# Rework of the recurrence's level loop: decay doubling moved from Pool to Vector, level-step order on Vector, placement of the context projections, and the PSUM bank of the first half's output

A Trainium2 kernel in raw Bass, reviewed for correctness before it was run.

## The reference

~~~python
import numpy as np
import jax
import jax.numpy as jnp
def _softmax(x, axis=-1):
    return jax.nn.softmax(x, axis=axis)
def _gelu(x):
    return jax.nn.gelu(x, approximate=True)
def _silu(x):
    return jax.nn.silu(x)
def _sigmoid(x):
    return jax.nn.sigmoid(x)
def _layernorm(x, axis=-1, eps=1e-05):
    m = jnp.mean(x, axis=axis, keepdims=True)
    v = jnp.var(x, axis=axis, keepdims=True)
    return (x - m) / jnp.sqrt(v + eps)
def _scatter_add(tgt, idx, src, axis=0):
    return tgt.at[idx].add(src)
def _segment_sum(src, seg, n):
    return jax.ops.segment_sum(src, seg, n)
kernel_name = 'mk_decoder_postln_d1_seqx_r8_448005'
def setup_inputs(seed: int=0):
    np.random.seed(seed)
    _w = jnp.asarray
    def _rec_inputs():
        import jax
        import jax.numpy as jnp
        _rk = jax.random.key(seed)
        x = -0.0002928 + 1 * jax.random.normal(jax.random.fold_in(_rk, 1), (16, 64, 128), jnp.float32)
        _lenS = 64 - jax.random.randint(jax.random.fold_in(_rk, 7), (16,), 0, max(1, 64 // 4) + 1, jnp.int32)
        _lenS2 = 64 - jax.random.randint(jax.random.fold_in(_rk, 8), (16,), 0, max(1, 64 // 4) + 1, jnp.int32)
        _ctx_1024P = jax.random.normal(jax.random.fold_in(_rk, 11), (16, 16, 128), jnp.float32)
        _ctx_1024c = jax.random.dirichlet(jax.random.fold_in(_rk, 511), 0.3 * jnp.ones((16,), jnp.float32), (16, 64))
        _ctx_1024t = jnp.einsum('bsk,bkd->bsd', _ctx_1024c, _ctx_1024P)
        _ctx_1024t = _ctx_1024t * jax.lax.rsqrt(jnp.mean(jnp.square(_ctx_1024t)) + 1e-12) * 0.953939
        ctx_1024 = 4.13588e-05 + 0.999923 * (_ctx_1024t + 0.3 * jax.random.normal(jax.random.fold_in(_rk, 611), (16, 64, 128), jnp.float32))
        _validS = jnp.arange(64)[None, :] < _lenS[:, None]
        _validS2 = jnp.arange(64)[None, :] < _lenS2[:, None]
        _causal = jnp.tril(jnp.ones((64, 64), dtype=bool))
        mask_BxS2_bk0 = jnp.logical_not(jnp.broadcast_to(_validS2[:, :], (16, 64)))
        return (x, ctx_1024, mask_BxS2_bk0)
    x, ctx_1024, mask_BxS2_bk0 = _rec_inputs()
    def _L0_attn_setup():
        import jax, jax.numpy as jnp
        import numpy as np
        from jax import lax
        B, T, H = (4, 128, 128)
        NH, KD, VD = (4, 64, 128)
        DK, DV = (KD // NH, VD // NH)
        R, R5, G = (32, 160, 64)
        EPS = 1e-05
        def _forward(h, x_proj_mu, xl_w1, xl_w2, xl_b2, x_out_w, x_bias, r_w, w_w1, w_w2, w_b, k_w, v_w, g_w, bonus, gn_weight, gn_bias, o_w):
            B_, T_, H_ = h.shape
            shifted = jnp.pad(h, ((0, 0), (1, 0), (0, 0)))[:, :T_]
            delta = shifted - h
            x_lerp = h + delta * x_proj_mu
            x0 = jnp.tanh(x_lerp @ xl_w1.T) @ xl_w2.T + xl_b2
            x1 = jnp.tanh(x0).reshape(B_, T_, 5, R)
            x2 = jnp.einsum('btnr,hnr->btnh', x1, x_out_w.reshape(H_, 5, R))
            mus = x2 + x_bias
            r_mu, w_mu, k_mu, v_mu, g_mu = (mus[:, :, i] for i in range(5))
            r = (h + delta * r_mu) @ r_w.T
            w_in = h + delta * w_mu
            w = jnp.tanh(w_in @ w_w1.T) @ w_w2.T + w_b
            k = (h + delta * k_mu) @ k_w.T
            v = (h + delta * v_mu) @ v_w.T
            g = (h + delta * g_mu) @ g_w.T
            r = r.reshape(B_, T_, NH, DK)
            k = k.reshape(B_, T_, NH, DK)
            v = v.reshape(B_, T_, NH, DV)
            wd = jnp.exp(-jnp.exp(w.reshape(B_, T_, NH, DK)))
            def step(S, xs):
                r_t, k_t, v_t, w_t = xs
                o_t = jnp.einsum('bhk,bhkv->bhv', r_t, S) + jnp.sum(r_t * bonus * k_t, -1, keepdims=True) * v_t
                S = S * w_t[..., None] + k_t[..., None] * v_t[..., None, :]
                return (S, o_t)
            xs = tuple((jnp.swapaxes(a, 0, 1) for a in (r, k, v, wd)))
            S0 = jnp.zeros((B_, NH, DK, DV), jnp.float32)
            _, oT = lax.scan(step, S0, xs)
            o = jnp.swapaxes(oT, 0, 1)
            mean = o.mean(-1, keepdims=True)
            var = o.var(-1, keepdims=True)
            o = ((o - mean) * lax.rsqrt(var + EPS)).reshape(B_, T_, VD)
            o = (o * gn_weight + gn_bias) * jax.nn.silu(g)
            return o @ o_w.T
        key = jax.random.key(seed)
        ks = jax.random.split(key, 20)
        n = lambda k, s, sc=0.02: jax.random.normal(k, s, dtype=jnp.float32) * sc
        return {'hidden_states': jax.random.normal(ks[0], (B, T, H), dtype=jnp.float32), 'x_proj_mu': n(ks[1], (H,), 0.1), 'xl_w1': n(ks[2], (R, H)), 'xl_w2': n(ks[3], (R5, R)), 'xl_b2': jnp.zeros((R5,), jnp.float32), 'x_out_w': n(ks[4], (H, R5)), 'x_bias': n(ks[5], (5, H), 0.1), 'r_w': n(ks[6], (KD, H)), 'w_w1': n(ks[7], (G, H)), 'w_w2': n(ks[8], (KD, G)), 'w_b': n(ks[9], (KD,), 0.1), 'k_w': n(ks[10], (KD, H)), 'v_w': n(ks[11], (VD, H)), 'g_w': n(ks[12], (VD, H)), 'bonus': n(ks[13], (NH, DK), 0.1), 'gn_weight': jnp.ones((VD,), jnp.float32), 'gn_bias': jnp.zeros((VD,), jnp.float32), 'o_w': n(ks[14], (H, VD))}
    _L0_attn_all = _L0_attn_setup()
    _L0_attn_in = {k: v for k, v in _L0_attn_all.items() if k in ('x_proj_mu', 'xl_w1', 'xl_w2', 'xl_b2', 'x_out_w', 'x_bias', 'r_w', 'w_w1', 'w_w2', 'w_b', 'k_w', 'v_w', 'g_w', 'bonus', 'gn_weight', 'gn_bias', 'o_w')}
    del _L0_attn_all
    def _L0_xattn_setup():
        import jax, jax.numpy as jnp
        import numpy as np
        D_MODEL = 128
        N_HEAD = 16
        D_H = D_MODEL // N_HEAD
        key = jax.random.key(seed)
        ks = jax.random.split(key, 12)
        B, LQ, LK = (4, 128, 256)
        s = 1.0 / np.sqrt(D_MODEL)
        inp = {'q_input': jax.random.normal(ks[0], (B, LQ, D_MODEL), jnp.float32), 'kv_input': jax.random.normal(ks[1], (B, LK, D_MODEL), jnp.float32), 'key_padding_mask': jax.random.randint(ks[2], (B, LK), 0, 2) > 0, 'W_Q': jax.random.normal(ks[3], (D_MODEL, D_MODEL), jnp.float32) * s, 'b_Q': jnp.zeros((D_MODEL,), jnp.float32), 'W_K': jax.random.normal(ks[4], (D_MODEL, D_MODEL), jnp.float32) * s, 'b_K': jnp.zeros((D_MODEL,), jnp.float32), 'W_V': jax.random.normal(ks[5], (D_MODEL, D_MODEL), jnp.float32) * s, 'b_V': jnp.zeros((D_MODEL,), jnp.float32), 'W_O': jax.random.normal(ks[6], (D_MODEL, D_MODEL), jnp.float32) * s, 'b_O': jnp.zeros((D_MODEL,), jnp.float32)}
        return inp
    _L0_xattn_all = _L0_xattn_setup()
    _L0_xattn_in = {k: v for k, v in _L0_xattn_all.items() if k in ('W_Q', 'b_Q', 'W_K', 'b_K', 'W_V', 'b_V', 'W_O', 'b_O')}
    del _L0_xattn_all
    def _L0_ffn_setup():
        import jax, jax.numpy as jnp
        import numpy as np
        import math
        B, S, D = (4, 256, 128)
        E, DFF = (16, 256)
        CAP_FACTOR = 2.0
        ROUTER_HIDDEN = 128
        CAPACITY = int(math.ceil(S * CAP_FACTOR / E))
        key = jax.random.key(seed)
        ks = jax.random.split(key, 6)
        def uinit(k, shape, fan_in):
            bound = math.sqrt(3.0) * math.sqrt(1.0 / 3.0) / math.sqrt(fan_in)
            return jax.random.uniform(k, shape, jnp.float32, -bound, bound)
        return {'hidden_states': jax.random.normal(ks[0], (B, S, D), jnp.float32), 'router_w1': jax.random.normal(ks[1], (D, ROUTER_HIDDEN), jnp.float32) / math.sqrt(D), 'router_w2': jax.random.normal(ks[2], (ROUTER_HIDDEN, E), jnp.float32) / math.sqrt(ROUTER_HIDDEN), 'w1': uinit(ks[3], (E, D, DFF), D), 'w2': uinit(ks[4], (E, D, DFF), D), 'w3': uinit(ks[5], (E, DFF, D), DFF)}
    _L0_ffn_all = _L0_ffn_setup()
    _L0_ffn_in = {k: v for k, v in _L0_ffn_all.items() if k in ('router_w1', 'router_w2', 'w1', 'w2', 'w3')}
    del _L0_ffn_all
    return {'x': x, 'ctx_1024': ctx_1024, 'mask_BxS2_bk0': mask_BxS2_bk0, 'L0_attn_x_proj_mu': _L0_attn_in['x_proj_mu'], 'L0_attn_xl_w1': _L0_attn_in['xl_w1'], 'L0_attn_xl_w2': _L0_attn_in['xl_w2'], 'L0_attn_xl_b2': _L0_attn_in['xl_b2'], 'L0_attn_x_out_w': _L0_attn_in['x_out_w'], 'L0_attn_x_bias': _L0_attn_in['x_bias'], 'L0_attn_r_w': _L0_attn_in['r_w'], 'L0_attn_w_w1': _L0_attn_in['w_w1'], 'L0_attn_w_w2': _L0_attn_in['w_w2'], 'L0_attn_w_b': _L0_attn_in['w_b'], 'L0_attn_k_w': _L0_attn_in['k_w'], 'L0_attn_v_w': _L0_attn_in['v_w'], 'L0_attn_g_w': _L0_attn_in['g_w'], 'L0_attn_bonus': _L0_attn_in['bonus'], 'L0_attn_gn_weight': _L0_attn_in['gn_weight'], 'L0_attn_gn_bias': _L0_attn_in['gn_bias'], 'L0_attn_o_w': _L0_attn_in['o_w'], 'L0_xattn_W_Q': _L0_xattn_in['W_Q'], 'L0_xattn_b_Q': _L0_xattn_in['b_Q'], 'L0_xattn_W_K': _L0_xattn_in['W_K'], 'L0_xattn_b_K': _L0_xattn_in['b_K'], 'L0_xattn_W_V': _L0_xattn_in['W_V'], 'L0_xattn_b_V': _L0_xattn_in['b_V'], 'L0_xattn_W_O': _L0_xattn_in['W_O'], 'L0_xattn_b_O': _L0_xattn_in['b_O'], 'L0_ffn_router_w1': _L0_ffn_in['router_w1'], 'L0_ffn_router_w2': _L0_ffn_in['router_w2'], 'L0_ffn_w1': _L0_ffn_in['w1'], 'L0_ffn_w2': _L0_ffn_in['w2'], 'L0_ffn_w3': _L0_ffn_in['w3']}
def reference(x, ctx_1024, mask_BxS2_bk0, L0_attn_x_proj_mu, L0_attn_xl_w1, L0_attn_xl_w2, L0_attn_xl_b2, L0_attn_x_out_w, L0_attn_x_bias, L0_attn_r_w, L0_attn_w_w1, L0_attn_w_w2, L0_attn_w_b, L0_attn_k_w, L0_attn_v_w, L0_attn_g_w, L0_attn_bonus, L0_attn_gn_weight, L0_attn_gn_bias, L0_attn_o_w, L0_xattn_W_Q, L0_xattn_b_Q, L0_xattn_W_K, L0_xattn_b_K, L0_xattn_W_V, L0_xattn_b_V, L0_xattn_W_O, L0_xattn_b_O, L0_ffn_router_w1, L0_ffn_router_w2, L0_ffn_w1, L0_ffn_w2, L0_ffn_w3):
    import jax
    import jax.numpy as jnp
    def _L0_attn_ref(hidden_states, x_proj_mu, xl_w1, xl_w2, xl_b2, x_out_w, x_bias, r_w, w_w1, w_w2, w_b, k_w, v_w, g_w, bonus, gn_weight, gn_bias, o_w):
        import jax, jax.numpy as jnp
        import numpy as np
        from jax import lax
        B, T, H = (4, 128, 128)
        NH, KD, VD = (4, 64, 128)
        DK, DV = (KD // NH, VD // NH)
        R, R5, G = (32, 160, 64)
        EPS = 1e-05
        def _forward(h, x_proj_mu, xl_w1, xl_w2, xl_b2, x_out_w, x_bias, r_w, w_w1, w_w2, w_b, k_w, v_w, g_w, bonus, gn_weight, gn_bias, o_w):
            B_, T_, H_ = h.shape
            shifted = jnp.pad(h, ((0, 0), (1, 0), (0, 0)))[:, :T_]
            delta = shifted - h
            x_lerp = h + delta * x_proj_mu
            x0 = jnp.tanh(x_lerp @ xl_w1.T) @ xl_w2.T + xl_b2
            x1 = jnp.tanh(x0).reshape(B_, T_, 5, R)
            x2 = jnp.einsum('btnr,hnr->btnh', x1, x_out_w.reshape(H_, 5, R))
            mus = x2 + x_bias
            r_mu, w_mu, k_mu, v_mu, g_mu = (mus[:, :, i] for i in range(5))
            r = (h + delta * r_mu) @ r_w.T
            w_in = h + delta * w_mu
            w = jnp.tanh(w_in @ w_w1.T) @ w_w2.T + w_b
            k = (h + delta * k_mu) @ k_w.T
            v = (h + delta * v_mu) @ v_w.T
            g = (h + delta * g_mu) @ g_w.T
            r = r.reshape(B_, T_, NH, DK)
            k = k.reshape(B_, T_, NH, DK)
            v = v.reshape(B_, T_, NH, DV)
            wd = jnp.exp(-jnp.exp(w.reshape(B_, T_, NH, DK)))
            def step(S, xs):
                r_t, k_t, v_t, w_t = xs
                o_t = jnp.einsum('bhk,bhkv->bhv', r_t, S) + jnp.sum(r_t * bonus * k_t, -1, keepdims=True) * v_t
                S = S * w_t[..., None] + k_t[..., None] * v_t[..., None, :]
                return (S, o_t)
            xs = tuple((jnp.swapaxes(a, 0, 1) for a in (r, k, v, wd)))
            S0 = jnp.zeros((B_, NH, DK, DV), jnp.float32)
            _, oT = lax.scan(step, S0, xs)
            o = jnp.swapaxes(oT, 0, 1)
            mean = o.mean(-1, keepdims=True)
            var = o.var(-1, keepdims=True)
            o = ((o - mean) * lax.rsqrt(var + EPS)).reshape(B_, T_, VD)
            o = (o * gn_weight + gn_bias) * jax.nn.silu(g)
            return o @ o_w.T
        return _forward(hidden_states, x_proj_mu, xl_w1, xl_w2, xl_b2, x_out_w, x_bias, r_w, w_w1, w_w2, w_b, k_w, v_w, g_w, bonus, gn_weight, gn_bias, o_w)
    def _L0_xattn_ref(q_input, kv_input, key_padding_mask, W_Q, b_Q, W_K, b_K, W_V, b_V, W_O, b_O):
        import jax, jax.numpy as jnp
        import numpy as np
        D_MODEL = 128
        N_HEAD = 16
        D_H = D_MODEL // N_HEAD
        B, LQ, _ = q_input.shape
        LK = kv_input.shape[1]
        q = q_input @ W_Q + b_Q
        k = kv_input @ W_K + b_K
        v = kv_input @ W_V + b_V
        q = q.reshape(B, LQ, N_HEAD, D_H).transpose(0, 2, 1, 3)
        k = k.reshape(B, LK, N_HEAD, D_H).transpose(0, 2, 1, 3)
        v = v.reshape(B, LK, N_HEAD, D_H).transpose(0, 2, 1, 3)
        sim = jnp.einsum('bhqd,bhkd->bhqk', q, k) / jnp.sqrt(jnp.float32(D_H))
        neg_inf = jnp.finfo(sim.dtype).min
        mask = key_padding_mask[:, None, None, :]
        sim = jnp.where(mask, neg_inf, sim)
        attn = jax.nn.softmax(sim, axis=-1)
        out = jnp.einsum('bhqk,bhkd->bhqd', attn, v)
        out = out.transpose(0, 2, 1, 3).reshape(B, LQ, D_MODEL)
        return out @ W_O + b_O
    def _L0_ffn_ref(hidden_states, router_w1, router_w2, w1, w2, w3):
        import jax, jax.numpy as jnp
        import numpy as np
        import math
        B, S, D = (4, 256, 128)
        E, DFF = (16, 256)
        CAP_FACTOR = 2.0
        ROUTER_HIDDEN = 128
        CAPACITY = int(math.ceil(S * CAP_FACTOR / E))
        b, s, d = hidden_states.shape
        e = w1.shape[0]
        cap = CAPACITY
        router_logits = jax.nn.silu(hidden_states @ router_w1) @ router_w2
        expert_probs = jax.nn.softmax(router_logits.transpose(0, 2, 1), axis=-1)
        expert_weights, token_indices = jax.lax.top_k(expert_probs, cap)
        expert_weights = expert_weights / (expert_weights.sum(-1, keepdims=True) + 1e-09)
        expert_inputs = jax.vmap(lambda h, i: h[i])(hidden_states, token_indices)
        gate = jax.nn.silu(jnp.einsum('becd,edf->becf', expert_inputs, w1))
        value = jnp.einsum('becd,edf->becf', expert_inputs, w2)
        expert_out = jnp.einsum('becf,efd->becd', gate * value, w3)
        weighted = expert_out * expert_weights[..., None]
        def combine(idx, vals):
            return jnp.zeros((s, d), vals.dtype).at[idx.reshape(-1)].add(vals.reshape(-1, d))
        output = jax.vmap(combine)(token_indices, weighted)
        return output
    x = _layernorm(x + _L0_attn_ref(x, L0_attn_x_proj_mu, L0_attn_xl_w1, L0_attn_xl_w2, L0_attn_xl_b2, L0_attn_x_out_w, L0_attn_x_bias, L0_attn_r_w, L0_attn_w_w1, L0_attn_w_w2, L0_attn_w_b, L0_attn_k_w, L0_attn_v_w, L0_attn_g_w, L0_attn_bonus, L0_attn_gn_weight, L0_attn_gn_bias, L0_attn_o_w), axis=-1)
    x = _layernorm(x + _L0_xattn_ref(x, ctx_1024, mask_BxS2_bk0, L0_xattn_W_Q, L0_xattn_b_Q, L0_xattn_W_K, L0_xattn_b_K, L0_xattn_W_V, L0_xattn_b_V, L0_xattn_W_O, L0_xattn_b_O), axis=-1)
    x = _layernorm(x + _L0_ffn_ref(x, L0_ffn_router_w1, L0_ffn_router_w2, L0_ffn_w1, L0_ffn_w2, L0_ffn_w3), axis=-1)
    return x
_drawn_inputs = setup_inputs
def setup_inputs(seed=0):
    import zlib
    import numpy as np
    out = dict(_drawn_inputs(seed))
    spreads = {'L0_attn_xl_b2': (0.0, 0.8),
     'L0_attn_gn_weight': (1.0, 0.6),
     'L0_attn_gn_bias': (0.0, 0.8),
     'L0_xattn_b_Q': (0.0, 0.411),
     'L0_xattn_b_K': (0.0, 0.8),
     'L0_xattn_b_V': (0.0, 0.1),
     'L0_xattn_b_O': (0.0, 0.1)}
    factors = {'L0_attn_x_proj_mu': 8.0,
     'L0_attn_xl_w1': 8.0,
     'L0_attn_xl_w2': 8.0,
     'L0_attn_x_out_w': 8.0,
     'L0_attn_x_bias': 6.903,
     'L0_attn_w_w1': 8.0,
     'L0_attn_w_w2': 8.0,
     'L0_attn_w_b': 8.0,
     'L0_attn_bonus': 8.0,
     'L0_ffn_router_w1': 7.659,
     'L0_ffn_router_w2': 7.532,
     'L0_ffn_w1': 5.905,
     'L0_ffn_w2': 5.716,
     'L0_ffn_w3': 5.696}
    for name, (base, spread) in spreads.items():
        noise = np.random.default_rng([zlib.crc32(name.encode()), seed]).standard_normal(out[name].shape)
        drawn = base * np.exp(spread * noise) if base else spread * noise
        out[name] = jnp.asarray(drawn.astype(out[name].dtype))
    for name, factor in factors.items():
        out[name] = (out[name] * factor).astype(out[name].dtype)
    return out
~~~

## The kernel before

This version passed the check below.

Parts that the change does not touch are left out, as marked.

~~~python
from contextlib import ExitStack
import concourse.bass as bass
from concourse import mybir
F32 = mybir.dt.float32
BF16 = mybir.dt.bfloat16
U8 = mybir.dt.uint8
U32 = mybir.dt.uint32
F32R = mybir.dt.float32r
ALU = mybir.AluOpType
ACT = mybir.ActivationFunctionType
AX_X = mybir.AxisListType.X
P = 128
B, S, D = 16, 64, 128
NPAIR = B // 2
HP = NPAIR // 2
HT = HP * P
NH, DK, DV = 4, 16, 32
XH, XD = 16, 8
R = 32
E, DFF, CAP = 16, 256, 32
EG = 4
EPS = 1e-5
MASKED = -1e30
KRING = 2
WRING = 4
ROWS = [0, 1]
GATHER = [(0, 0), (1, 0), (0, 1), (1, 1)]
GBANK = [2, 3, 4, 5]
GACT = [4] * 3 + [3] * 5
AFTER = [dict(oT=6, proj=7, x2T=6, hr=7, lg=6), dict(oT=4, proj=5, x2T=4, hr=5, lg=7)]
TAIL = [dict(o=0, oT=2, proj=3, x1T=2, q=3), dict(o=7, oT=6, proj=7, x1T=6, q=7)]
TURN = [5] * 12 + [0, 1, 2, 3]
LEVELS = [1, 2, 4, 8, 16, 32]
def decoder_kernel(nc, ap, cols, out):
    with ExitStack() as ctx:
        def sb(name, shape, dt=F32):
            return ctx.enter_context(nc.sbuf_tensor(name, shape, dt))
        def sem(name):
            return ctx.enter_context(nc.semaphore(name))
        def sbuf(stack):
            return lambda name, shape, dt=F32: stack.enter_context(nc.sbuf_tensor(name, shape, dt))
        wb = sb("wb", [P, ap["wb"].shape[1]])
        cb = sb("cb", [P, ap["cb"].shape[1]], BF16)
        zeros = sb("zeros", [P, 512], BF16)
        minus_half = sb("minus_half", [P, HP])
        eps = sb("eps", [P, 1])
        table_call = sb("table_call", [P, 1])
        res = sb("res", [P, 2, HP, D])
        stats = sb("stats", [P, 2, HP, 6])
        mv = sb("mv", [P, 2, HP, 2])
        veps = sb("veps", [P, 2, HP])
        std = sb("std", [P, 2, HP])
        rstd = sb("rstd", [P, 2, HP])
        shift = sb("shift", [P, HP])
        x1 = sb("x1", [P, 2, HP, D])
# ... lines 56 to 62 left out
        with ExitStack() as attention:
            sa = sbuf(attention)
            oatt = sa("oatt", [P, NPAIR, XH, XD])
            oT = sa("oT", [P, 2, HT])
            xTn = sa("xTn", [P, 2, HT])
            hr = sa("hr", [P, 2, HT])
# ... lines 69 to 80 left out
            mask_row = sa("mask_row", [2, NPAIR, S], BF16)
            bqs = sa("bqs", [P, 2])
            khead_h = sa("khead_h", [P, 2, KRING, XH // 2, S], F32R)
            khead_l = sa("khead_l", [P, 2, KRING, XH // 2, S], F32R)
            vhead = sa("vhead", [P, NPAIR, 2, XH // 2, 2, XD + 1])
            x_tm = sa("x_tm", [P, NPAIR, D])
            with ExitStack() as recurrent:
                se = sbuf(recurrent)
                shiftd = se("shiftd", [P, 2, 5, HT])
                xT = se("xT", [P, B, S])
                ctxT = se("ctxT", [P, NPAIR, 2, S])
                delta = se("delta", [P, B, S])
                lerp = se("lerp", [P, 2, HT])
                low1 = se("low1", [P, 2, HT])
                mixA = se("mixA", [P, 2, HT])
                mixB = se("mixB", [P, 2, HT])
                wlow = se("wlow", [64, 2, HT])
                expw = se("expw", [P, 2, HP * S])
                v_tm = se("v_tm", [P, 2, HP, D])
                gate_t = se("gate_t", [P, 2, HT])
                gate = se("gate", [P, 2, HT])
                kbonus = se("kbonus", [P, 2, HP, P])
                kdecay = se("kdecay", [P, 2, HP, P])
                rdecay = se("rdecay", [P, 2, HP * NH, S])
                total = [se(f"total{n}", [P, 2, HP * NH, S // n]) for n in LEVELS]
                attT = se("attT", [P, 2, HP * NH, S])
                gsum = se("gsum", [P, 2, HP * NH])
                gvar = se("gvar", [P, 2, HP * NH])
                gstd = se("gstd", [P, 2, HP * NH])
                grstd = se("grstd", [P, 2, HP * NH])
                gcen = se("gcen", [P, 2, HP * NH, DV])
                gsq = mixA[:].rearrange("p f (g v) -> p f g v", v=DV)
                gout = lerp[:].rearrange("p f (q d) -> p f q d", d=D)
                kc = mixB[:].rearrange("p f (g q s) -> p f g q s", g=2, q=HP)
                kc_h = kbonus[:].rearrange("p f q t -> p f (q t)").rearrange("p f (g q s) -> p f g q s", g=2, q=HP)
                kc_l = low1[:].rearrange("p f (g q s) -> p f g q s", g=2, q=HP)
            qdiag_h = sa("qdiag_h", [P, 2, NPAIR, P], F32R)
            qdiag_l = sa("qdiag_l", [P, 2, NPAIR, P], F32R)
            smax = sa("smax", [P, 2, 8])
            scen = sa("scen", [P, 2, 8, S])
            prob = sa("prob", [P, 2, 512])
            probT = sa("probT", [P, 2, 4, P])
            oden = sa("oden", [P, 2, XH])
            query = sa("query", [P, 2, 2, HP * S])
        place = sb("place", [P, E // EG, B, S])
        y = sb("y", [P, 4, 4, D])
        yT = sb("yT", [P, 2, B, EG, CAP])
        sg = sb("sg", [P, 2, 512])
        hid = sb("hid", [P, 2, 512])
# ... lines 130 to 143 left out
        ps = ctx.enter_context(nc.psum_tensor("ps", [P, 8, 512], F32))
        def bank(hf, i):
            return ps[:, 4 * hf + i, :]
        ld_x, ld_w0, ld_wa, ld_xtm, ld_ctx, ld_wb = [sem(f"ld_x{hf}") for hf in range(2)], sem("ld_w0"), sem("ld_wa"), sem("ld_xtm"), sem("ld_ctx"), sem("ld_wb")
# ... lines 148 to 150 left out
        names = """zeros_done zeroed lerp_done low1_mm low1_done mix_mm mixA_done mixB_done x2_mm muls_done
            r_mm k_mm w1_mm wlow_done w2_mm expw_done tot_ready v_mm g_mm v_done gate_t_done gate_done
            kbonus_done kmix_done kdecay_done rx_ready lvl_mm eps_done ident_done att_done upd_r upd_k upd_t o_mm gcen_done gsq_done gvar_done
            gstd_done ghalf_done gw_done gb_done gcw_done gout_done oT_mm oT_done proj_mm var_done std_done veps_done rstd_done x1_done x1b_done x1T_mm x1T_done
            kv_mm kc_done vhead_done khead_done const_done q_mm qdiag_done query_done qrest_done kch_done s_mm scen_done smax_done prob_done pT_mm
# ... lines 156 to 184 left out
        def token_delta(engine, hf):
            engine.wait_ge(ld_x[hf], 16)
            bs = slice(8 * hf, 8 * hf + 8)
            engine.tensor_tensor(delta[:, bs, 1:S], xT[:, bs, 0:S - 1], xT[:, bs, 1:S], ALU.subtract).then_inc(delta_done[hf], 1)
            engine.tensor_scalar(delta[:, bs, 0:1], xT[:, bs, 0:1], -1.0, None, ALU.mult).then_inc(delta_done[hf], 1)
        @block.tensor
        def _(pe):
# ... lines 192 to 197 left out
            for hf in range(2):
                pe.wait_ge(s["lerp_done"], hf + 1)
                pe.matmul(bank(hf, 0), const("xl_w1T"), lerp[:, hf, :], start=True, stop=True).then_inc(s["low1_mm"], 1)
            for hf in range(2):
                pe.wait_ge(s["low1_done"], hf + 1)
                pe.matmul(bank(hf, 1), const("xl_w2T")[:, 0:P], low1[:, hf, :], start=True, stop=True).then_inc(s["mix_mm"], 1)
                pe.matmul(bank(hf, 2), const("xl_w2T")[:, P:], low1[:, hf, :], start=True, stop=True).then_inc(s["mix_mm"], 1)
            slot = [0, 3, 1, 2, 0]
            pe.wait_ge(ld_wa, 16)
# ... lines 207 to 226 left out
            for hf in range(2):
                pe.wait_ge(shifted[hf], 2)
                pe.wait_ge(s["muls_done"], 4 + hf + 1)
                pe.matmul(bank(hf, 1)[0:64, :], const("w_w1T"), shiftd[:, hf, 1, :], start=True, stop=True).then_inc(s["w1_mm"], 1)
            for hf in range(2):
                pe.wait_ge(shifted[hf], 4)
# ... lines 233 to 247 left out
            def gates(hf):
                pe.wait_ge(shifted[hf], 5)
                for n in range(HP):
                    mm = pe.matmul(bank(hf, 0)[:, n * D:(n + 1) * D], shiftd[:, hf, 4, n * P:(n + 1) * P], const("g_wT"),
                                   start=True, stop=True)
                mm.then_inc(s["g_mm"], 1)
            def context_keys(hf):
                if hf == 0:
                    pe.wait_ge(ld_ctx, 16)
                    pe.wait_ge(ld_wb, 16)
                pe.wait_ge(s["expw_done"], hf + 1)
                for g in range(2):
                    for par in range(2):
                        mm = pe.matmul(bank(hf, 1)[64 * par:64 * par + 64, g * 256:(g + 1) * 256], const("W_K")[:, 64 * g:64 * g + 64],
                                       ctxT[:, HP * hf:HP * hf + HP, par, :], start=True, stop=True)
                mm.then_inc(s["kv_mm"], 1)
            def context_values(hf):
                pe.wait_ge(s["gate_done"], hf + 1)
                for b in range(8):
                    for hh in range(2):
                        mm = pe.matmul(bank(hf, 0)[64 * hh:64 * hh + 64, b * 64:b * 64 + 64], ctxT[:, HP * hf + b // 2, b % 2, :],
                                       const("W_V2")[:, hh * 64:hh * 64 + 64], start=True, stop=True)
                mm.then_inc(s["kv_mm"], 1)
            def level(step, hf):
                n = LEVELS[max(step - 1, 0)]
                if step == 0:
                    pe.wait_ge(s["kbonus_done"], hf + 1)
                    pe.wait_ge(s["rx_ready"], hf + 1)
                    pe.wait_ge(s["v_done"], hf + 1)
                elif step == 1:
                    pe.wait_ge(s["kmix_done"], hf + 1)
                    pe.wait_ge(s["kdecay_done"], hf + 1)
                else:
                    pe.wait_ge(s["upd_r"], 2 * (step - 2) + hf + 1)
                    pe.wait_ge(s["upd_k"], 2 * (step - 2) + hf + 1)
                    pe.wait_ge(s["att_done"], 2 * (step - 2) + hf + 1)
                stat = kbonus if step < 2 else kdecay
                for q in range(HP):
                    rd = rdecay[:, hf, q * NH:(q + 1) * NH, :].rearrange("p h (b two n) -> p h b two n", two=2, n=n)[:, :, :, min(step, 1), :]
                    mm = pe.matmul(bank(hf, 2 + step % 2)[:, q * P:(q + 1) * P], stat[:, hf, q, :], rd, start=True, stop=True)
                mm.then_inc(s["lvl_mm"], 1)
            for step in range(7):
                for hf in range(2):
                    level(step, hf)
                if step == 0:
                    gates(0)
                    gates(1)
                if step == 1:
                    context_keys(0)
                    context_keys(1)
                if step == 3:
                    context_values(0)
                if step == 4:
                    context_values(1)
            pe.wait_ge(s["kc_done"], 2)
            for hf in range(2):
                pe.wait_ge(s["att_done"], 12 + hf + 1)
                if hf == 0:
                    pe.wait_ge(s["vhead_done"], 1)
                for q in range(HP):
                    if q % 2 == 1:
                        stay_warm(1, 1)
                    for h in range(NH):
                        for par in range(2):
                            rows = slice(64 * par, 64 * par + 64)
                            mm = pe.matmul(ps[:, TAIL[hf]["o"]][rows, q * D + h * DV:q * D + (h + 1) * DV], attT[rows, hf, q * NH + h, :],
                                           v_tm[rows, hf, q, h * DV:(h + 1) * DV], start=True, stop=True)
                mm.then_inc(s["o_mm"], 1)
            def transposes(b, src, signal, pairs_of=None, before=0):
                for q in range(HP):
                    if pairs_of:
                        pe.wait_ge(s[pairs_of], before + q + 1)
                    mm = pe.transpose(ps[:, b, q * P:(q + 1) * P], src[:, q, :], ident)
                mm.then_inc(s[signal], 1)
            def project(hf, b, w):
                for q in range(HP):
                    mm = pe.matmul(ps[:, b, q * P:(q + 1) * P], oT[:, hf, q * P:(q + 1) * P], w, start=True, stop=True)
                mm.then_inc(s["proj_mm"], 1)
            for hf in range(2):
                if hf == 0:
                    stay_warm(24, 1)
                pe.wait_ge(s["gout_done"], hf + 1)
                transposes(TAIL[hf]["oT"], gout[:, hf], "oT_mm")
                stay_warm(3, 1)
                pe.wait_ge(s["oT_done"], hf + 1)
                project(hf, TAIL[hf]["proj"], const("o_wT"))
            for hf in range(2):
                if hf == 0:
                    stay_warm(12, 1)
                transposes(TAIL[hf]["x1T"], x1[:, hf], "x1T_mm", "x1_done", HP * hf)
            for hf in range(2):
                pe.wait_ge(s["x1T_done"], hf + 1)
                src = xTn[:, hf, :].rearrange("p (n a s) -> p a n s", a=2, s=S)
                for g in range(2):
                    for par in range(2):
                        mm = pe.matmul(ps[64 * par:64 * par + 64, TAIL[hf]["q"], g * 256:(g + 1) * 256], const("W_Q")[:, 64 * g:64 * g + 64],
                                       src[:, par], start=True, stop=True)
                mm.then_inc(s["q_mm"], 1)
            pe.wait_ge(s["vhead_done"], 2)
            N2 = 2 * NPAIR
            def scores(i):
# ... lines 349 to 558 left out
        def _(pool):
# ... lines 560 to 566 left out
            for t in (kbonus, kdecay):
                pool.memset(t[:], 0.0).then_inc(s["zeroed"], 1)
            token_delta(pool, 1)
            xh = xT[:].rearrange("p (f b) s -> p f (b s)", f=2)
            for n in range(5):
                pool.wait_ge(s["muls_done"], 2 * n + 2)
                pool.tensor_tensor(shiftd[:, 1, n, :], shiftd[:, 1, n, :], xh[:, 1, :], ALU.add).then_inc(shifted[1], 1)
            pool.memset(vhead[:], 0.0).then_inc(s["zeroed"], 1)
            pool.wait_ge(s["zeroed"], 3)
            for hh in range(2):
                link(pool.memset(vhead[64 * hh:64 * hh + 64, :, :, :, hh, XD:XD + 1].rearrange("p n a c x -> p (n a c) x"), 1.0))
            pool.wait_ge(s["kdecay_done"], 2)
            for lv in range(5):
                n = LEVELS[lv]
                for hf in range(2):
                    if lv == 0:
                        pool.wait_ge(s["tot_ready"], hf + 1)
                    if lv >= 1:
                        pool.wait_ge(s["upd_t"], 2 * (lv - 1) + hf + 1)
                        pool.wait_ge(s["lvl_mm"], 2 * (lv + 1) + hf + 1)
                        pool.wait_ge(s["upd_k"], 2 * (lv - 1) + hf + 1)
                    if 2 * lv + hf >= 1:
                        pool.wait_ge(s["upd_k"], 2 * lv + hf)
                    tot = total[lv][:, hf].rearrange("p g (b two) -> p g b two", two=2)
                    pool.tensor_tensor(total[lv + 1][:, hf], tot[:, :, :, 0], tot[:, :, :, 1], ALU.mult).then_inc(s["upd_t"], 1)
                    pool.wait_ge(s["upd_t"], 2 * lv + hf + 1)
                    for par in range(2):
                        rows = slice(64 * par, 64 * par + 64)
                        kd = kdecay[rows, hf, :, 64 * par:64 * par + 64].rearrange("p q (b two n) -> p q b two n", two=2, n=n)[:, :, :, 0, :]
                        tk = tot[rows].rearrange("p (q h) b two -> p q h b two", h=NH)[:, :, 0, :, 1]
                        mm = pool.tensor_tensor(kd, kd, tk[:, :, :, None].broadcast_to([64, HP, S // (2 * n), n]), ALU.mult)
                        if par == 0:
                            link(mm)
                    mm.then_inc(s["upd_k"], 1)
            pool.wait_ge(s["upd_k"], 10)
            pool.wait_ge(s["g_mm"], 2)
            pool.memset(qdiag_h[:].bitcast(F32), 0.0).then_inc(s["zeroed"], 1)
            pool.memset(qdiag_l[:].bitcast(F32), 0.0).then_inc(s["zeroed"], 1)
            pool.wait_ge(ld_wb, 16)
            for hf in range(2):
                half_gate = gate_t[:, hf].rearrange("p (q d) -> p q d", d=D)
                pool.wait_ge(s["ghalf_done"], hf + 1)
                pool.tensor_tensor(gate[:, hf].rearrange("p (q d) -> p q d", d=D), half_gate,
                                   const("gnw")[:, None, :].broadcast_to([P, HP, D]), ALU.mult).then_inc(s["gw_done"], 1)
                pool.wait_ge(s["gw_done"], hf + 1)
                pool.tensor_tensor(half_gate, half_gate, const("gnb")[:, None, :].broadcast_to([P, HP, D]), ALU.mult).then_inc(s["gb_done"], 1)
            pool.wait_ge(s["eps_done"], 2)
            def inverse_deviation(k, hf):
                pool.wait_ge(s["veps_done"], 2 * (k - 1) + hf + 1)
                pool.tensor_tensor(rstd[:, hf], veps[:, hf], minus_half[:], ALU.pow).then_inc(s["rstd_done"], 1)
# ... lines 617 to 619 left out
            for hf in range(2):
                for q in range(HP):
                    if hf == 0 and q == KRING:
                        for h2 in range(2):
                            pool.wait_ge(s["x1T_mm"], h2 + 1)
                            pool.tensor_tensor(x1[:, h2], x1[:, h2], const("b_O")[:, None, :].broadcast_to([P, HP, D]), ALU.add).then_inc(s["x1b_done"], 1)
                    if HP * hf + q >= KRING:
                        pool.wait_ge(s["s_mm"], 2 * (HP * hf + q - KRING) + 2)
                    for g in range(2):
                        for keys, spread in ((kc_h, khead_h), (kc_l, khead_l)):
                            kq = keys[:, hf, g, q, None, :].broadcast_to([P, 8, S])
                            mm = pool.tensor_tensor(spread[:, g, q % KRING], kq, const("hm8")[:, :, None].broadcast_to([P, 8, S]), ALU.mult)
                    mm.then_inc(s["khead_done"], 1)
            for hf in range(2):
# ... lines 634 to 641 left out
            for hf in range(2):
                pool.wait_ge(s["topw_done"], hf + 1)
                pool.tensor_tensor(dwgt[:, hf], topw[:, hf, None, :].broadcast_to([P, E, CAP]),
                                   const("hme")[:, :, None].broadcast_to([P, E, CAP]), ALU.mult).then_inc(s["dwgt_done"], 1)
            for e in range(2, E):
                rest_of_weights(e)
                if 5 <= e < 13:
                    eg, hf = (e - 5) // 2, (e - 5) % 2
                    pool.wait_ge(s["eq_done"], e - 4)
                    pl = place[:, eg, 8 * hf:8 * hf + 8, :]
                    pool.tensor_tensor(pl, pl, pcol[:, hf, 1, eg, :, None].broadcast_to([P, 8, S]), ALU.mult).then_inc(s["place_done"], 1)
            for hf in range(2):
                inverse_deviation(2, hf)
        @block.scalar
        def _(act):
# ... lines 657 to 668 left out
            for hf in range(2):
                act.wait_ge(s["low1_mm"], hf + 1)
                act.activation(low1[:, hf, :], bank(hf, 0), ACT.Tanh).then_inc(s["low1_done"], 1)
            for hf in range(2):
                act.wait_ge(s["mix_mm"], 2 * hf + 1)
                act.activation(mixA[:, hf, :], bank(hf, 1), ACT.Tanh, bias=const("xl_b2")).then_inc(s["mixA_done"], 1)
                act.wait_ge(s["mix_mm"], 2 * hf + 2)
                act.activation(mixB[:, hf, :], bank(hf, 2), ACT.Tanh, bias=const("xl_b24")).then_inc(s["mixB_done"], 1)
            act.wait_ge(ld_wa, 16)
            for hf in range(2):
                act.wait_ge(s["w1_mm"], hf + 1)
                act.activation(wlow[:, hf, :], bank(hf, 1)[0:64, :], ACT.Tanh).then_inc(s["wlow_done"], 1)
            for hf in range(2):
                act.wait_ge(s["v_mm"], hf + 1)
                act.activation(v_tm[:, hf].rearrange("p q d -> p (q d)"), bank(hf, 2), ACT.Copy).then_inc(s["v_done"], 1)
                act.wait_ge(s["k_mm"], hf + 1)
                if hf == 0:
# ... lines 686 to 697 left out
            def decays(hf):
                act.wait_ge(s["w2_mm"], hf + 1)
                act.activation(expw[:, hf, :], bank(hf, 1)[:, 0:HP * S], ACT.Exp, bias=const("w_b")).then_inc(s["expw_done"], 1)
                act.wait_ge(s["expw_done"], hf + 1)
                for h in range(NH):
                    tt = total[0][:, hf].rearrange("p (q h) s -> p q h s", h=NH)[:, :, h, :]
                    mm = act.activation(tt, expw[:, hf, :].rearrange("p (q s) -> p q s", s=S), ACT.Exp, scale=-1.0)
                mm.then_inc(s["tot_ready"], 1)
            decays(0)
            for hf in range(2):
# ... lines 708 to 715 left out
            for hf in range(2):
                act.wait_ge(s["g_mm"], hf + 1)
                act.activation(gate_t[:, hf, :], bank(hf, 0), ACT.Tanh, scale=0.5).then_inc(s["gate_t_done"], 1)
            for hf in range(2):
                act.wait_ge(s["gate_done"], hf + 1)
# ... lines 721 to 737 left out
            for hf in range(2):
                act.wait_ge(s["gvar_done"], hf + 1)
                act.activation(gstd[:, hf], gvar[:, hf], ACT.Sqrt, bias=eps[:], scale=1.0 / DV).then_inc(s["gstd_done"], 1)
            def copy_T(dst, hf, b, mm_sem, k, done_sem):
                act.wait_ge(s[mm_sem], k)
                act.activation(dst[:, hf, :], ps[:, b, :], ACT.Copy).then_inc(s[done_sem], 1)
            for hf in range(2):
                copy_T(oT, hf, TAIL[hf]["oT"], "oT_mm", hf + 1, "oT_done")
# ... lines 746 to 850 left out
        def _(dve):
# ... lines 852 to 861 left out
            for hf in range(2):
                dve.wait_ge(delta_done[hf], 2)
                dve.scalar_tensor_tensor(lerp[:, hf, :], dh[:, hf], const("mu"), xh[:, hf], ALU.mult, ALU.add).then_inc(s["lerp_done"], 1)
            link(dve.memset(attT[:], 0.0))
            dve.wait_ge(ld_c, 32)
            link(dve.tensor_scalar(mask_row[:], key_mask[:], MASKED, None, ALU.mult))
            slot = [0, 3, 1, 2, 0]
            dve.wait_ge(ld_wa, 16)
            for n in range(5):
                for hf in range(2):
                    dve.wait_ge(s["x2_mm"], 2 * n + hf + 1)
                    dve.scalar_tensor_tensor(shiftd[:, hf, n, :], bank(hf, slot[n]), const("x_bias")[:, n:n + 1], dh[:, hf],
                                             ALU.add, ALU.mult).then_inc(s["muls_done"], 1)
                dve.wait_ge(s["muls_done"], 2 * n + 1)
                dve.tensor_tensor(shiftd[:, 0, n, :], shiftd[:, 0, n, :], xh[:, 0], ALU.add).then_inc(shifted[0], 1)
            for hf in range(2):
                dve.wait_ge(s["r_mm"], hf + 1)
                rps = bank(hf, 3)[:, 0:HP * S].rearrange("p (q s) -> p q s", s=S)
                dve.tensor_tensor(rdecay[:, hf].rearrange("p (q h) s -> p q h s", h=NH), rps[:, :, None, :].broadcast_to([P, HP, NH, S]),
                                  const("hm4")[:, None, :, None].broadcast_to([P, HP, NH, S]), ALU.mult).then_inc(s["rx_ready"], 1)
            def gate_of(hf):
                dve.wait_ge(s["gate_t_done"], hf + 1)
                dve.scalar_tensor_tensor(gate[:, hf, :], gate_t[:, hf, :], 1.0, bank(hf, 0), ALU.add, ALU.mult).then_inc(s["gate_done"], 1)
            def context_values(hf):
                if hf == 0:
                    dve.wait_ge(pool_chain, 2)
                dve.wait_ge(s["kv_mm"], 2 + hf + 1)
                for hh in range(2):
                    rows = slice(64 * hh, 64 * hh + 64)
                    dst = vhead[rows, HP * hf:HP * hf + HP, :, :, hh, 0:XD].rearrange("p n a c x -> p (n a) c x")
                    mm = dve.tensor_tensor(dst, bank(hf, 0)[rows].rearrange("p (b c x) -> p b c x", c=8, x=XD),
                                           const("b_V")[rows].rearrange("p (c x) -> p c x", c=8)[:, None].broadcast_to([64, 8, 8, XD]), ALU.add)
                mm.then_inc(s["vhead_done"], 1)
            dve.wait_ge(ld_wb, 16)
            masks = const("masks").bitcast(U32).rearrange("p (l n) -> p l n", l=7)
            for step in range(7):
                n = LEVELS[max(step - 1, 0)]
                for hf in range(2):
                    dve.wait_ge(s["lvl_mm"], 2 * step + hf + 1)
                    dst = attT[:, hf].rearrange("p g (b two n) -> p g b two n", two=2, n=n)[:, :, :, min(step, 1), :]
                    msk = masks[:, step].rearrange("p (b n) -> p b n", n=n)[:, None].broadcast_to([P, HP * NH, S // (2 * n), n])
                    src = bank(hf, 2 + step % 2).rearrange("p (g b n) -> p g b n", g=HP * NH, n=n)
                    dve.copy_predicated(dst, msk, src).then_inc(s["att_done"], 1)
                    if 1 <= step <= 5:
                        lv = step - 1
                        if lv == 0:
                            dve.wait_ge(s["tot_ready"], hf + 1)
                            dve.wait_ge(s["rx_ready"], hf + 1)
                        else:
                            dve.wait_ge(s["upd_t"], 2 * (lv - 1) + hf + 1)
                            dve.wait_ge(s["upd_r"], 2 * (lv - 1) + hf + 1)
                        rd = rdecay[:, hf].rearrange("p g (b two n) -> p g b two n", two=2, n=n)[:, :, :, 1, :]
                        tt = total[lv][:, hf].rearrange("p g (b two) -> p g b two", two=2)[:, :, :, 0]
                        dve.tensor_tensor(rd, rd, tt[:, :, :, None].broadcast_to([P, HP * NH, S // (2 * n), n]), ALU.mult).then_inc(s["upd_r"], 1)
                if step == 2:
                    gate_of(0)
                    gate_of(1)
                if step == 4:
                    context_values(0)
                if step == 5:
                    context_values(1)
            for hf in range(2):
                dve.wait_ge(s["o_mm"], hf + 1)
                o = ps[:, TAIL[hf]["o"]].rearrange("p (g v) -> p g v", v=DV)
                link(dve.reduce_sum(gsum[:, hf], o, AX_X))
                dve.scalar_tensor_tensor(gcen[:, hf], gsum[:, hf, :, None].broadcast_to([P, HP * NH, DV]), -1.0 / DV, o,
                                         ALU.mult, ALU.add).then_inc(s["gcen_done"], 1)
            for hf in range(2):
                dve.wait_ge(s["gsq_done"], hf + 1)
                dve.reduce_sum(gvar[:, hf], gsq[:, hf], AX_X).then_inc(s["gvar_done"], 1)
            for hf in range(2):
                dve.wait_ge(s["gw_done"], hf + 1)
                gc = gcen[:, hf].rearrange("p g v -> p (g v)")
                dve.tensor_tensor(gc, gc, gate[:, hf, :], ALU.mult).then_inc(s["gcw_done"], 1)
            for hf in range(2):
                dve.wait_ge(s["gstd_done"], hf + 1)
                link(dve.reciprocal(grstd[:, hf], gstd[:, hf]))
                dve.wait_ge(s["gcw_done"], hf + 1)
                dve.wait_ge(s["gb_done"], hf + 1)
                link(dve.tensor_tensor(gout[:, hf].rearrange("p q (h v) -> p (q h) v", v=DV), gcen[:, hf],
                                       grstd[:, hf, :, None].broadcast_to([P, HP * NH, DV]), ALU.mult))
                g2 = gout[:, hf].rearrange("p q d -> p (q d)")
                dve.tensor_tensor(g2, g2, gate_t[:, hf, :], ALU.add).then_inc(s["gout_done"], 1)
            def residual(k, hf, b, other):
                link(dve.tensor_tensor(res[:, hf], ps[:, b].rearrange("p (q d) -> p q d", q=HP), other, ALU.add))
# ... lines 947 to 950 left out
            def variances(k, hf):
# ... lines 952 to 957 left out
                dve.tensor_scalar(veps[:, hf], mv[:, hf, :, 1], EPS, None, ALU.add).then_inc(s["veps_done"], 1)
            def normalise(k, hf, dst, signal):
                if k == 0:
                    dve.wait_ge(s["std_done"], hf + 1)
                    link(dve.reciprocal(rstd[:, hf], std[:, hf]))
                else:
                    dve.wait_ge(s["rstd_done"], 2 * (k - 1) + hf + 1)
                for q in range(HP):
                    dve.tensor_scalar(dst[:, hf, q, :], res[:, hf, q, :], mv[:, hf, q, 0:1], rstd[:, hf, q:q + 1],
                                      ALU.subtract, ALU.mult).then_inc(s[signal], 1)
            dve.wait_ge(ld_xtm, 16)
            for hf in range(2):
                dve.wait_ge(s["proj_mm"], hf + 1)
                residual(0, hf, TAIL[hf]["proj"], x_tm[:, HP * hf:HP * hf + HP, :])
            for hf in range(2):
                normalise(0, hf, x1, "x1_done")
# ... lines 974 to 989 left out
            def full_queries(hf):
                dve.wait_ge(s["q_mm"], hf + 1)
                for g in range(2):
                    dve.tensor_scalar(query[:, hf, g], ps[:, TAIL[hf]["q"], 256 * g:256 * g + 256], XD ** -0.5, bqs[:, g:g + 1],
                                      ALU.mult, ALU.add).then_inc(s["query_done"], 1)
            def rest_of_queries(hf, g):
                dve.wait_ge(s["qdiag_done"], 2 * hf + g + 1)
# ... lines 997 to 1007 left out
            for i in range(2 * NPAIR):
# ... lines 1009 to 1017 left out
                if i >= 2:
                    dve.wait_ge(s["prob_done"], i - 1)
                dve.tensor_tensor(scen[:, i % 2], sc, smax[:, i % 2, :, None].broadcast_to([P, 8, S]), ALU.subtract).then_inc(s["scen_done"], 1)
                if i >= 4 and i % 2 == 0:
                    divide(i // 2 - 2)
# ... lines 1023 to 1026 left out
            def router_gate(hf):
                dve.wait_ge(s["th_done"], hf + 1)
                dve.scalar_tensor_tensor(hr[:, hf, :], hr[:, hf, :], 1.0, ps[:, AFTER[hf]["hr"], :], ALU.add, ALU.mult).then_inc(s["hr_done"], 1)
            def router_max(hf):
                dve.wait_ge(s["lg_mm"], hf + 1)
                link(dve.tensor_reduce(lmax[:, hf:hf + 1], ps[:, AFTER[hf]["lg"], 0:S], AX_X, ALU.max))
                dve.tensor_scalar(lmax[:, hf:hf + 1], lmax[:, hf:hf + 1], -0.5, None, ALU.mult).then_inc(s["lmax_done"], 1)
            def router_softmax(hf):
                dve.wait_ge(s["lexp_done"], hf + 1)
# ... lines 1036 to 1043 left out
            def positions(hf):
                link(dve.tensor_copy(topf[:, hf], topi[:, hf]))
                dve.tensor_tensor(didx[:, hf], topf[:, hf, None, :].broadcast_to([P, E, CAP]),
                                  const("hme")[:, :, None].broadcast_to([P, E, CAP]), ALU.mult).then_inc(s["didx_done"], 1)
            def weight_sum(hf):
                return dve.reduce_sum(tsum[:, hf:hf + 1], topv[:, hf], AX_X)
# ... lines 1050 to 1053 left out
            def normalised_weights(hf):
                dve.tensor_scalar(topw[:, hf], topv[:, hf], tsum[:, hf:hf + 1], None, ALU.mult).then_inc(s["topw_done"], 1)
            def columns(hf):
                dve.wait_ge(s["col_mm"], hf + 1)
# ... lines 1058 to 1109 left out
            for e in range(E):
                for f in range(2):
                    dve.wait_ge(s["sg_done"], 2 * e + f + 1)
                    dve.wait_ge(s["up_mm"], 2 * e + f + 1)
                    if e >= 1:
                        dve.wait_ge(s["hl_done"], 2 * (e - 1) + f + 1)
                    dve.tensor_tensor(hid[:, f, :], sg[:, f, :], ps[:, 2 * f + 1, :], ALU.mult).then_inc(s["hid_done"], 1)
                for f in range(2):
                    dve.wait_ge(s["hh_done"], 2 * e + f + 1)
# ... lines 1119 to 1123 left out
                if 3 <= e < 11:
                    eg, hf = (e - 3) // 2, (e - 3) % 2
                    dve.tensor_tensor(place[:, eg, 8 * hf:8 * hf + 8, :], const("trow")[:, None, :].broadcast_to([P, 8, S]),
                                      pcol[:, hf, 0, eg, :, None].broadcast_to([P, 8, S]), ALU.is_equal).then_inc(s["eq_done"], 1)
                if e >= 5:
                    copy_y(e - 5)
# ... lines 1130 to 1138 left out
            dve.wait_ge(s["rstd_done"], 3)
            dve.scalar_tensor_tensor(shift[:], mv[:, 0, :, 0], -1.0, rstd[:, 0], ALU.mult, ALU.mult).then_inc(s["shift_done"], 1)
            dve.wait_ge(s["rstd_done"], 4)
            for q in range(HP):
                dve.tensor_scalar(x3[:, 1, q, :], ps[:, 7, q * D:(q + 1) * D], mv[:, 1, q, 0:1], rstd[:, 1, q:q + 1],
                                  ALU.subtract, ALU.mult).then_inc(s["x3_done"], 1)
def kernel(**inputs):
    import numpy as np
# ... lines 1147 to 1192 left out
    put("wb", "b_Q", np.tile(i["xattn_b_Q"].reshape(2, 64), (1, 2)).T)
    put("wb", "b_K", np.tile(i["xattn_b_K"].reshape(2, 64), (1, 2)).T)
# ... lines 1195 to 1231 left out
    ap = {k: nc.dram_tensor("in_" + k, v.shape, mybir.dt.from_np(v.dtype), kind="ExternalInput").ap() for k, v in arrays.items()}
    out = nc.dram_tensor("out_0", (B, S, D), F32, kind="ExternalOutput").ap()
# ... lines 1234 to 1237 left out
~~~

## The change

The change shortens the critical path of the log-depth recurrence. The decay products `total[lv + 1]` move from Pool to Vector as `double_decays`, so Pool only scales `kdecay`. Vector now updates `rdecay` before it copies the level's PSUM into `attT`, so TensorE can start the next level sooner. The context key and value matmuls are spread one half per step, the Vector evacuation of the values moves behind the loop, and the first half's output goes to bank 3 so it need not wait for `vhead`.

~~~diff
--- before.py
+++ after.py
@@ -27,9 +27,9 @@
 GATHER = [(0, 0), (1, 0), (0, 1), (1, 1)]
 GBANK = [2, 3, 4, 5]
 GACT = [4] * 3 + [3] * 5
 AFTER = [dict(oT=6, proj=7, x2T=6, hr=7, lg=6), dict(oT=4, proj=5, x2T=4, hr=5, lg=7)]
-TAIL = [dict(o=0, oT=2, proj=3, x1T=2, q=3), dict(o=7, oT=6, proj=7, x1T=6, q=7)]
+TAIL = [dict(o=3, oT=2, proj=3, x1T=2, q=3), dict(o=7, oT=6, proj=7, x1T=6, q=7)]
 TURN = [5] * 12 + [0, 1, 2, 3]
 LEVELS = [1, 2, 4, 8, 16, 32]
 def decoder_kernel(nc, ap, cols, out):
     with ExitStack() as ctx:
@@ -101,9 +101,9 @@
                 gate = se("gate", [P, 2, HT])
                 kbonus = se("kbonus", [P, 2, HP, P])
                 kdecay = se("kdecay", [P, 2, HP, P])
                 rdecay = se("rdecay", [P, 2, HP * NH, S])
-                total = [se(f"total{n}", [P, 2, HP * NH, S // n]) for n in LEVELS]
+                total = [se(f"total{n}", [P, 2, HP * NH, S // n]) for n in LEVELS[:5]]
                 attT = se("attT", [P, 2, HP * NH, S])
                 gsum = se("gsum", [P, 2, HP * NH])
                 gvar = se("gvar", [P, 2, HP * NH])
                 gstd = se("gstd", [P, 2, HP * NH])
@@ -291,20 +291,15 @@
                     level(step, hf)
                 if step == 0:
                     gates(0)
                     gates(1)
-                if step == 1:
-                    context_keys(0)
-                    context_keys(1)
-                if step == 3:
-                    context_values(0)
-                if step == 4:
-                    context_values(1)
+                if step in (2, 3):
+                    context_keys(step - 2)
+                if step in (4, 5):
+                    context_values(step - 4)
             pe.wait_ge(s["kc_done"], 2)
             for hf in range(2):
                 pe.wait_ge(s["att_done"], 12 + hf + 1)
-                if hf == 0:
-                    pe.wait_ge(s["vhead_done"], 1)
                 for q in range(HP):
                     if q % 2 == 1:
                         stay_warm(1, 1)
                     for h in range(NH):
@@ -587,10 +582,8 @@
                         pool.wait_ge(s["upd_k"], 2 * (lv - 1) + hf + 1)
                     if 2 * lv + hf >= 1:
                         pool.wait_ge(s["upd_k"], 2 * lv + hf)
                     tot = total[lv][:, hf].rearrange("p g (b two) -> p g b two", two=2)
-                    pool.tensor_tensor(total[lv + 1][:, hf], tot[:, :, :, 0], tot[:, :, :, 1], ALU.mult).then_inc(s["upd_t"], 1)
-                    pool.wait_ge(s["upd_t"], 2 * lv + hf + 1)
                     for par in range(2):
                         rows = slice(64 * par, 64 * par + 64)
                         kd = kdecay[rows, hf, :, 64 * par:64 * par + 64].rearrange("p q (b two n) -> p q b two n", two=2, n=n)[:, :, :, 0, :]
                         tk = tot[rows].rearrange("p (q h) b two -> p q h b two", h=NH)[:, :, 0, :, 1]
@@ -891,18 +884,23 @@
                     dst = vhead[rows, HP * hf:HP * hf + HP, :, :, hh, 0:XD].rearrange("p n a c x -> p (n a) c x")
                     mm = dve.tensor_tensor(dst, bank(hf, 0)[rows].rearrange("p (b c x) -> p b c x", c=8, x=XD),
                                            const("b_V")[rows].rearrange("p (c x) -> p c x", c=8)[:, None].broadcast_to([64, 8, 8, XD]), ALU.add)
                 mm.then_inc(s["vhead_done"], 1)
+            def double_decays(lv, hf):
+                if lv == 0:
+                    dve.wait_ge(s["tot_ready"], hf + 1)
+                else:
+                    dve.wait_ge(s["upd_t"], 2 * (lv - 1) + hf + 1)
+                tot = total[lv][:, hf].rearrange("p g (b two) -> p g b two", two=2)
+                dve.tensor_tensor(total[lv + 1][:, hf], tot[:, :, :, 0], tot[:, :, :, 1], ALU.mult).then_inc(s["upd_t"], 1)
             dve.wait_ge(ld_wb, 16)
             masks = const("masks").bitcast(U32).rearrange("p (l n) -> p l n", l=7)
             for step in range(7):
                 n = LEVELS[max(step - 1, 0)]
                 for hf in range(2):
+                    if 1 <= step <= 4:
+                        double_decays(step - 1, hf)
                     dve.wait_ge(s["lvl_mm"], 2 * step + hf + 1)
-                    dst = attT[:, hf].rearrange("p g (b two n) -> p g b two n", two=2, n=n)[:, :, :, min(step, 1), :]
-                    msk = masks[:, step].rearrange("p (b n) -> p b n", n=n)[:, None].broadcast_to([P, HP * NH, S // (2 * n), n])
-                    src = bank(hf, 2 + step % 2).rearrange("p (g b n) -> p g b n", g=HP * NH, n=n)
-                    dve.copy_predicated(dst, msk, src).then_inc(s["att_done"], 1)
                     if 1 <= step <= 5:
                         lv = step - 1
                         if lv == 0:
                             dve.wait_ge(s["tot_ready"], hf + 1)
@@ -912,15 +910,17 @@
                             dve.wait_ge(s["upd_r"], 2 * (lv - 1) + hf + 1)
                         rd = rdecay[:, hf].rearrange("p g (b two n) -> p g b two n", two=2, n=n)[:, :, :, 1, :]
                         tt = total[lv][:, hf].rearrange("p g (b two) -> p g b two", two=2)[:, :, :, 0]
                         dve.tensor_tensor(rd, rd, tt[:, :, :, None].broadcast_to([P, HP * NH, S // (2 * n), n]), ALU.mult).then_inc(s["upd_r"], 1)
+                    dst = attT[:, hf].rearrange("p g (b two n) -> p g b two n", two=2, n=n)[:, :, :, min(step, 1), :]
+                    msk = masks[:, step].rearrange("p (b n) -> p b n", n=n)[:, None].broadcast_to([P, HP * NH, S // (2 * n), n])
+                    src = bank(hf, 2 + step % 2).rearrange("p (g b n) -> p g b n", g=HP * NH, n=n)
+                    dve.copy_predicated(dst, msk, src).then_inc(s["att_done"], 1)
                 if step == 2:
                     gate_of(0)
                     gate_of(1)
-                if step == 4:
-                    context_values(0)
-                if step == 5:
-                    context_values(1)
+            for hf in range(2):
+                context_values(hf)
             for hf in range(2):
                 dve.wait_ge(s["o_mm"], hf + 1)
                 o = ps[:, TAIL[hf]["o"]].rearrange("p (g v) -> p g v", v=DV)
                 link(dve.reduce_sum(gsum[:, hf], o, AX_X))
~~~

## The check

The check is the build for the chip, then a run in the instruction-level simulator with its race detector on. The run must end, and the outputs must be finite and agree with the reference within bounds. The ways it can end:

A. it passes
B. a data race: two accesses to the same memory (SBUF, PSUM or DRAM) that nothing orders, a PSUM bank conflict among them
C. a semaphore race: a wait that different increments can meet, or an increment or clear that is not ordered with a wait and can change what the wait sees
D. deadlock or hang: instructions wait on each other for ever, whether the build finds the cycle, the simulator stops, or the run times out
E. NaN or inf turns up in an output or on the way
F. wrong values: finite, but they differ from the reference by more than the check allows
G. a read of memory that was never written or still holds another tile's data, or an access out of bounds
H. the build refuses the kernel: no space, an operand or instruction that the hardware rules do not allow, or a check of the builder such as low-precision accumulation
I. the chip stops the program with an error

## The review, before the run

**`upd_t` counts.** `double_decays` runs for steps 1 to 4 and two halves, giving 8 increments, all from Vector. The largest waits are `2 * (lv - 1) + hf + 1` with lv=4, hf=1, which is 8, on both Pool and Vector. The order (lv, hf) matches the waits. No visible line waits for the old total of 10. `LEVELS[:5]` leaves indices 0 to 4; the highest write is `total[4]` and the highest read is `total[4]`. Safe.

**`total` readers.** Pool reads `total[lv]` behind `tot_ready` or `upd_t`. Vector's own read-after-write is behind `upd_t` of (lv-1, hf). Safe.

**`kdecay` on Pool.** The in-place update still waits for `lvl_mm` of the last reader, for its own earlier `upd_k`, and for `link` on the first half of the rows. Safe.

**`rdecay`.** The update is still behind `lvl_mm >= 2*step+hf+1`, so TensorE has finished reading the block that is overwritten. Safe.

**Level banks.** Level s+1 may now start while the copy of level s is running. It writes the other bank of the pair 2/3, and `att_done >= 2*(step-2)+hf+1` covers that bank's previous reader. No bank is shared.

**`kv_mm`.** The order is still keys 0, keys 1, values 0, values 1. Key matmuls run later than before, so `kc_h` in `kbonus` is still written after level 1. Values wait for `gate_done`, which Vector gives after step 2 without needing anything from those matmuls. No cycle found.

**Bank 3 for `o`.** `att_done >= 13` covers the copy of step 5 half 0 from bank 3. The projection into bank 3 follows `gout_done`, which follows both reads of `o`. This mirrors half 1 on bank 7. Bank 0 is next used after `vhead_done >= 2`, so dropping the wait for 1 is safe.

**Aliased SBUF.** `qdiag_h` and `qdiag_l` cover only `shiftd`, and `g_mm >= 2` orders that. Removing the last `total` moves only tensors behind it.

**`attT`: the least trusted place.** Successive `copy_predicated` calls write overlapping access patterns. Step 1 (n=1) writes odd positions and step 2 (n=2) writes positions 2 and 3 of every four, so position 3 is shared. Every later adjacent pair overlaps too.

Before, Vector issued copy(s,hf), then the `rdecay` update that raised `upd_r`. Level s+1 waited for that `upd_r`, and Vector waited for its `lvl_mm` before copy(s+1,hf). So copy(s) was known complete, though no line said so.

Now `upd_r` is raised before copy(s,hf). Take s=1, hf=0, with copy(1,0) raising `att_done` to 3:
- Level (2,0) waits `upd_r >= 1`, `upd_k >= 1` and `att_done >= 1`.
- Vector's waits before copy(2,0) are `upd_t >= 1`, `lvl_mm >= 5` and `upd_r >= 1`.

Every Vector increment in that list precedes copy(1,0). Pool's `upd_k` depends only on `tot_ready` there. No wait proves `att_done >= 3`.

The overlapping writes are therefore ordered only by Vector's queue. The Trainium skill (VectorE: DVE Perf Modes) says the drain is not a data-visibility fence and that a same-engine read-after-write needs a semaphore or an intervening op. Several ops do intervene here, and the writes are in queue order, so values should be right.

A detector that demands a semaphore path would still object, and a predicated copy may also count as reading its destination. The kernel elsewhere waits for such pairs, as in `link(dve.memset(attT[:], 0.0))` and `pool.wait_ge(s["zeroed"], 3)`. If same-engine write order is accepted, nothing else visible fails.

**Numerics.** The same products are formed in the same pairing, and the copy does not depend on `rdecay`. No dtype changes.

Chances: A 40%, B 49%, C 3%, D 3%, E 1%, F 1%, G 1%, H 1%, I 1%.

Forecast: B.

## The result

The version failed with a data race.

~~~text
RaceCondition: Single-core race (core 0)
WRITE(attT) without proper synchronization with prior op WRITE(attT) which is DVE instruction #29, but this WRITE is only synchronized with DVE instructions through #28.
Prior Instruction I-2407 : DVE CopyPredicated out=[dt.float32@attT_set+1:[[2048, 128], [2, 512]]] in=[dt.uint32@wb_set+1525:[[1717, 128], [0, 16], [1, 32]], dt.float32@ps_set+1536:[[4096, 128], [1, 512]]]  update:S[att_done]++1
Current Instruction I-2421 : DVE CopyPredicated out=[dt.float32@attT_set+2:[[2048, 128], [4, 256], [1, 2]]] in=[dt.uint32@wb_set+1557:[[1717, 128], [0, 16], [1, 32]], dt.float32@ps_set+1024:[[4096, 128], [1, 512]]]  update:S[att_done]++1
~~~

## The repair

A later version passed the same check. Against the failing version:

~~~diff
--- before.py
+++ after.py
@@ -905,18 +905,20 @@
                         if lv == 0:
                             dve.wait_ge(s["tot_ready"], hf + 1)
                             dve.wait_ge(s["rx_ready"], hf + 1)
                         else:
                             dve.wait_ge(s["upd_t"], 2 * (lv - 1) + hf + 1)
                             dve.wait_ge(s["upd_r"], 2 * (lv - 1) + hf + 1)
                         rd = rdecay[:, hf].rearrange("p g (b two n) -> p g b two n", two=2, n=n)[:, :, :, 1, :]
                         tt = total[lv][:, hf].rearrange("p g (b two) -> p g b two", two=2)[:, :, :, 0]
                         dve.tensor_tensor(rd, rd, tt[:, :, :, None].broadcast_to([P, HP * NH, S // (2 * n), n]), ALU.mult).then_inc(s["upd_r"], 1)
+                    if step >= 1:
+                        dve.wait_ge(s["att_done"], 2 * (step - 1) + hf + 1)
                     dst = attT[:, hf].rearrange("p g (b two n) -> p g b two n", two=2, n=n)[:, :, :, min(step, 1), :]
                     msk = masks[:, step].rearrange("p (b n) -> p b n", n=n)[:, None].broadcast_to([P, HP * NH, S // (2 * n), n])
                     src = bank(hf, 2 + step % 2).rearrange("p (g b n) -> p g b n", g=HP * NH, n=n)
                     dve.copy_predicated(dst, msk, src).then_inc(s["att_done"], 1)
                 if step == 2:
                     gate_of(0)
                     gate_of(1)
             for hf in range(2):
                 context_values(hf)
~~~

## Why

**The fault.** The change moves `dve.copy_predicated(dst, msk, src).then_inc(s["att_done"], 1)` below the `rdecay` update that raises `upd_r`. That removes the only chain of semaphores that showed one level's copy complete before the next level's copy began.

**Which trips the message names.** The prior write has pattern `attT_set+1:[[2048, 128], [2, 512]]` and reads `ps_set+1536`. That is odd positions of half 0 out of bank 3, so step 1, hf=0. The current write has pattern `attT_set+2:[[2048, 128], [4, 256], [1, 2]]` and reads `ps_set+1024`. That is positions 2 and 3 of every four out of bank 2, so step 2, hf=0. Both write position 3 of every four.

**What Vector has waited for before copy(2,0).**
- `double_decays(1, 0)` waits for `upd_t` >= 1, raised at step 1 before copy(1,0).
- `dve.wait_ge(s["lvl_mm"], 2 * step + hf + 1)` is `lvl_mm` >= 5, the matmuls of level (2,0).
- Level (2,0) itself waited for `upd_r` >= 1, `upd_k` >= 1 and `att_done` >= 1. The first is the `rdecay` update of (1,0), now just before copy(1,0). Pool's first `upd_k` needs `tot_ready` from ScalarE and nothing later from Vector than the earlier setup. The third is copy(0,0).
- `dve.wait_ge(s["upd_r"], 2 * (lv - 1) + hf + 1)` at lv=1 is `upd_r` >= 1 again.

Copy(1,0) raises `att_done` to 3, and nothing in the list asks for 3. This fits the message: the prior copy is `#29`, and the current one is synchronized only through `#28`. In code order the Vector instruction just before copy(1,0) is the `rdecay` update with `upd_r`. The numbers cannot be counted from the start, since the head of Vector's program is left out.

**Why the version before passed.** There the copy came first and the `rdecay` update second. TensorE's wait for `upd_r` >= 1 before level (2,0), which reached Vector through `lvl_mm` >= 5, therefore also covered the earlier copy(1,0) on the same engine. Vector's own wait for `upd_r` >= 1 stood after copy(2,0) there. The wait was there for `rdecay`, and the copy was protected only because it stood in front.

**How far it reaches.** The message shows one pair. By reading, the same gap exists for copy(s,hf) against copy(s+1,hf) for s = 1 to 5 in both halves, since level s+1 always waits for an `upd_r` raised before copy(s,hf). Steps 0 and 1 write even and odd positions and do not overlap. Step 2 against step 0 is covered by `att_done` >= 1 in half 0 and `att_done` >= 2 in half 1.

**The repair.** It consists of two lines: `if step >= 1:` and `dve.wait_ge(s["att_done"], 2 * (step - 1) + hf + 1)`. On the lines shown only the copies raise `att_done`, in the order (step, hf), so that value is exactly copy(step-1, hf). For step 2, hf=0 it is 3. At step 1 the wait orders a pair that does not overlap and costs only the wait.

The wait stands after the `rdecay` update, so `upd_r` still goes out early, as the change intended. It cannot deadlock, because the increment comes from an instruction earlier in the same queue. It is a real completion order, not merely a way to quiet the checker.

The later version differs by these lines only. The moved decay doubling, the shorter `total`, the bank change to `o=3` and the moved context projections remain in it and passed, so they are not the cause.

**Not settled.** Whether two levels ever write the same element is not shown: the mask contents are in left-out lines, and the message names access patterns, not mask values. The failing version's output values are not shown.

## On a chip

Probably only the checker objects. The Trainium skill (VectorE: DVE Perf Modes) measured a stale same-engine read-after-write between consecutive ops and found that one intervening Vector op removes it; the code puts five between copy(1,0) and copy(2,0). No page measures two overlapping predicated writes, so this is an inference and was not run on a chip.

## The review in hindsight

The review was right, and it named the very pair in the message. The deciding step was working out s=1, hf=0 with real counts: copy(1,0) raises `att_done` to 3, and every Vector increment that the waits before copy(2,0) reach precedes copy(1,0), so "No wait proves `att_done >= 3`." It also saw that the old order of copy and `rdecay` update had given the protection.

Its account of the old version also holds: the proof ran through TensorE and `lvl_mm`, and Vector's own wait on `upd_r` came after the copy. One side remark found no support in the message. It suggested that a predicated copy may count as reading its destination; the message lists only the mask and PSUM as inputs and reports a write against a write.

## What to carry to other kernels

When an instruction is moved past one that raises a semaphore, list what that semaphore used to cover: on Vector, this detector also took a wait for it as proof that the engine's earlier instructions were complete, and that cover can be lost without any wait being edited. For two writes by Vector to overlapping patterns, look for a wait whose counted value is at or after the first write, or an explicit drain between them, since queue order alone did not satisfy this race detector. Here a wait on the first write's own semaphore, at the count which that write raises, restored the order and could stand after the early increment, so the reordering was kept.
